# A change to a kernel

A Trainium2 kernel in raw Bass. Each change is traced through the code before it is run; then its result is given, and at the end why.

## The inputs

From the reference program:

~~~python
kernel_name = 'mk_flamingo_gated_d2_seqx_r8_9032a4'
~~~

The reference program's inputs, by name, type and shape:

~~~text
x: float32 [64, 64, 256]
ctx_2048: float32 [64, 64, 256]
g_xattn: float32 [2]
g_ffn: float32 [2]
L0_xattn_Wq: float32 [64, 64]
L0_xattn_bq: float32 [64]
L0_xattn_Wk: float32 [64, 64]
L0_xattn_bk: float32 [64]
L0_xattn_Wv: float32 [64, 64]
L0_xattn_bv: float32 [64]
L0_xattn_Wo: float32 [64, 64]
L0_xattn_bo: float32 [64]
L0_ffn_gate_w: float32 [256, 8]
L0_ffn_w_gate_up: float32 [8, 256, 1024]
L0_ffn_w_down: float32 [8, 512, 256]
L0_ffn_shared_gate_up: float32 [256, 1024]
L0_ffn_shared_down: float32 [512, 256]
L1_xattn_w_input: float32 [8, 32, 32]
L1_xattn_b_input: float32 [8, 32]
L1_xattn_w_a: float32 [8, 32, 32]
L1_xattn_b_a: float32 [8, 32]
L1_xattn_a_param: float32 [256]
L1_ffn_W1: float32 [1024, 256]
L1_ffn_W2: float32 [256, 1024]
L1_ffn_W3: float32 [1024, 256]
~~~

## The kernel

This version passes the check below. Parts that the changes do not touch are left out, as marked.

~~~python
import itertools
import math
from contextlib import ExitStack
import numpy as np
import concourse.bass as bass
from concourse import mybir
F32 = mybir.dt.float32
F32R = mybir.dt.float32r
I32 = mybir.dt.int32
U32 = mybir.dt.uint32
ACT = mybir.ActivationFunctionType
ALU = mybir.AluOpType
AX_X = mybir.AxisListType.X
P = 128
BATCH, CH, D = 64, 64, 256
TILES = BATCH * CH // P
HEADS, DH = 8, 8
UNITS, UH = 4, 4
EXPERTS, FF = 8, 512
FF2 = 1024
GROUP = 512
GT = GROUP // P
GROUPS = BATCH * CH // GROUP
EPS = 1e-5
RING = 4
# ... lines 26 to 55 left out
def attention(nc, dram, x, ident, tanh_gain, first, first_sems):
# ... lines 57 to 61 left out
    with ExitStack() as ctx:
        def sb(name, shape, dt=F32):
            return ctx.enter_context(nc.sbuf_tensor(name, shape, dt))
        def ps(name, shape, dt=F32):
            return ctx.enter_context(nc.psum_tensor(name, shape, dt))
        def sem(name):
            return nc.alloc_semaphore(name)
        w_in = sb("w_in", [P, 5, P])
        w_out = sb("w_out", [P, P])
        bias = sb("bias", [P, 6])
# ... lines 72 to 82 left out
        stats = sb("stats", [P, 6])
# ... lines 84 to 87 left out
        xn = sb("xn", [P, D])
# ... lines 89 to 92 left out
        part = {a: sb(f"{a}_part", [P, 2, D], F32R) for a in "qk"}
# ... lines 94 to 153 left out
        def _(sp):
            rows = dram["x"].rearrange("(n b) c t -> (b c) n t", b=2)
# ... lines 156 to 299 left out
        def _(dve):
# ... lines 301 to 306 left out
            def stats_of(n, c, i, k):
                wait_count(dve, s["stats_done"], n + k)
                dve.wait_ge(x_loaded[(c + k) % RING], 16 * uses(c, i, k))
                nc.vector.bn_stats(stats[:], x_row(n + k)).then_inc(s["stats_raw"], 1)
                dve.wait_ge(s["stats_raw"], n + k + 1)
                wait_count(dve, s["xn_ready"], n + k)
                wait_alone(dve)
                nc.vector.bn_aggr(mean_var[:], stats[:]).then_inc(s["stats_done"], 1)
# ... lines 315 to 337 left out
            def split_max(n, c):
                dve.wait_ge(s["max_taken"], (n + 1) * STEPS)
                wait_count(dve, s["m_turned"], n)
                rows = row_max[c % 2][:].rearrange("p (j v) -> p j v", j=UH)
# ... lines 342 to 370 left out
                last.then_inc(first_sems["stats_raw"], 1)
                dve.wait_ge(first_sems["stats_raw"], 1)
# ... lines 373 to 413 left out
        def _(act):
            act.wait_ge(more_consts_in, 3 * 16)
            nc.scalar.activation(tanh_gain[:], gains[:], ACT.Tanh).then_inc(s["tanh_ready"], 1)
            def body(n, c, i):
                for p in range(STEPS):
# ... lines 419 to 441 left out
                    if p == 6 and there(n, c, -2):
                        act.wait_ge(s["y_projected"], n - 1)
                        act.wait_ge(s["y_free"], n - 1)
                        nc.scalar.activation(y_sb[:], misc[:, 0:D], ACT.Identity, bias=out_bias[:],
                                             scale=tanh_gain[:, 0:1]).then_inc(s["y_taken"], 1)
# ... lines 447 to 457 left out
        def _(pe):
# ... lines 459 to 466 left out
            def scores(c, p):
                r = (c + 1) % RING
                for at in range(2):
                    for half_ in range(2):
                        u, j = (2 * p + at) // UH, (2 * p + at) % UH
                        rows = slice(32 * j, 32 * j + 32)
                        yield (s_ps[p % 2][:, at, half_, :], q_st[r][rows, u, half_ * P:(half_ + 1) * P],
                               k_st[r][rows, u, :])
            def scores_turned(bank, c, k, t):
                r = (c + k) % RING
                for at in range(2):
                    for half_ in range(2):
                        u, j = (2 * t + at) // UH, (2 * t + at) % UH
                        rows = slice(32 * j, 32 * j + 32)
# ... lines 481 to 518 left out
            def use_values(n, c, p):
                k, t = later(p, LAG + 2)
                if there(n, c, k):
                    r, u, half_ = (c + k) % RING, t // 2, t % 2
# ... lines 523 to 616 left out
def experts(nc, dram, x, ident, tanh_gain, xs, ys, result_at, shares, attn, flow, w13, xn_all, w2_parts,
# ... lines 618 to 623 left out
    XT_RING, XN_RING = 3, 4
# ... lines 625 to 627 left out
    with ExitStack() as ctx:
        def sb(name, shape, dt=F32):
            return ctx.enter_context(nc.sbuf_tensor(name + "_moe", shape, dt))
        def ps(name, shape, dt=F32):
            return ctx.enter_context(nc.psum_tensor(name + "_moe", shape, dt))
        def sem(name):
            return nc.alloc_semaphore(name + "_moe")
# ... lines 635 to 638 left out
        stats, mean_var, var_eps, rstd, shift, half = \
# ... lines 640 to 644 left out
        ones = sb("ones", [P, P])
# ... lines 646 to 649 left out
        xn = [xn_all[:, r, :, :] for r in range(XN_RING)]
# ... lines 651 to 672 left out
        both = sb("both", [P, 2, TILES])
# ... lines 674 to 689 left out
        before = sb("before", [P, NT_PAD])
# ... lines 691 to 708 left out
        g_ps = [ps(f"g_ps{r}", [P, GROUP]) for r in range(2)]
        u_ps = [ps(f"u_ps{r}", [P, GROUP]) for r in range(2)]
        y_ps = ps("y_ps", [P, GT, D])
        t_ps = [ps(f"t_ps{r}", [P, GROUP]) for r in range(2)]
# ... lines 713 to 756 left out
        def _(sp):
# ... lines 758 to 783 left out
            def body(n, c, i):
# ... lines 785 to 792 left out
                if there(n, -1):
                    sp.wait_ge(r2["y_taken"], n)
                    rows = ys[(n - 1) * P:n * P, :] if isinstance(n, int) else ys[bass.ds((n - 1) * P, P), :]
# ... lines 796 to 800 left out
        def _(pool):
# ... lines 802 to 813 left out
            def split(p):
                if p < 6:
                    pool.wait_ge(piece_in[p % 2], 16 * (p // 2 + 1))
                else:
                    pool.wait_ge(piece_brought[p % 2], 16 * (p // 2 - 2))
                ring = p // 3 % 3
                nc.gpsimd.tensor_copy(w_all[:, ring, 0, p % 3, :], stage[p % 2][:]).then_inc(s["w_high"], 1)
                pool.wait_ge(s["w_high"], p - 2)
                nc.gpsimd.tensor_tensor(w_all[:, ring, 1, p % 3, :], stage[p % 2][:],
                                        w_all[:, ring, 0, p % 3, :].bitcast(F32), ALU.subtract).then_inc(s["w_split"], 1)
# ... lines 824 to 897 left out
        def _(act):
# ... lines 899 to 904 left out
            def norm_of(j):
# ... lines 906 to 908 left out
                for t in range(GT):
                    last = nc.scalar.activation(xn[j % XN_RING][:, t, :], x[:, GT * j + t, :], ACT.Identity,
                                                bias=shift[:, t:t + 1], scale=rstd[:, t:t + 1])
# ... lines 912 to 996 left out
        def _(dve):
            def stats_of(j):
                for t in range(GT):
                    last = nc.vector.bn_stats(stats[:, t, :], x[:, GT * j + t, :])
                last.then_inc(s["stats_raw"], 1)
                dve.wait_ge(s["stats_raw"], j + 1)
                wait_count(dve, s["eps_added"], j)
                wait_alone(dve)
                for t in range(GT):
                    last = nc.vector.bn_aggr(mean_var[:, t, :], stats[:, t, :])
                last.then_inc(s["stats_done"], 1)
# ... lines 1008 to 1103 left out
            def add(g):
                dve.wait_ge(s["down_done"], CHUNKS * (g + 1))
                rows = x[:, GT * g:GT * g + GT, :]
# ... lines 1107 to 1278 left out
            def body(n, c, i):
# ... lines 1280 to 1295 left out
                if turning(n) is not None:
                    q = turning(n)
                    part = slice(q * GROUP, (q + 1) * GROUP)
# ... lines 1299 to 1324 left out
        def _(pe):
            def turn(j):
                pe.wait_ge(s["xn_ready"], j + 1)
                wait_count(pe, s["lo_taken"], 2 * j)
                wait_count(pe, s["logits_ready"], j)
                wait_count(pe, s["rows_made"], j - 1)
                for kc in range(2):
                    for t in range(GT):
                        last = nc.tensor.transpose(t_ps[kc][:, t * P:(t + 1) * P],
                                                   xn[j % XN_RING][:, t, kc * P:(kc + 1) * P], ident[:])
                    last.then_inc(s["turned"], 1)
# ... lines 1336 to 1489 left out
def gate_and_ffn(nc, dram, x, ident, tanh_gain, ys, result_at, shares, attn, w13, w2, context,
# ... lines 1491 to 1495 left out
    with ExitStack() as ctx:
        def sb(name, shape, dt=F32):
            return ctx.enter_context(nc.sbuf_tensor(name + "_tail", shape, dt))
        def ps(name, shape, dt=F32):
            return ctx.enter_context(nc.psum_tensor(name + "_tail", shape, dt))
        def sem(name):
            return nc.alloc_semaphore(name + "_tail")
# ... lines 1503 to 1507 left out
        ones = sb("ones", [P, 1])
        half = sb("half", [P, GT])
        gate_w = sb("gate_w", [P, 2, 2, P])
        gate_hi = sb("gate_hi", [P, 2, 2, P], F32R)
        gate_lo = sb("gate_lo", [P, 2, 2, P], F32R)
        bias = sb("bias", [P, 2, 2])
        half_bias = sb("half_bias", [P, 2, 2])
        tanh_early = sb("tanh_early", [P, 2])
        a_param = sb("a_param", [P, 2])
        decay = sb("decay", [P, 2])
# ... lines 1518 to 1520 left out
        pooled = sb("pooled", [P, 2, BATCH])
        gathered = [sb(f"gathered{q}", [P, D]) for q in range(GATHERS)]
        stats, mean_var, var_eps, rstd, shift = ({k: sb(f"{name}_{k}", [P, GT, *more]) for k in ("gate", "ffn")}
                                                 for name, more in (("stats", [6]), ("mean_var", [2]), ("var_eps", []),
                                                                    ("rstd", []), ("shift", [])))
        xn = sb("xn", [P, GT, D])
        z_hi = sb("z_hi", [P, 2, GROUP], F32R)
        z_lo = sb("z_lo", [P, 2, GROUP], F32R)
        gated = sb("gated", [P, 2, GROUP])
        tanh_x = sb("tanh_x", [P, 2, GROUP])
        a = sb("a", [P, 2, GROUP])
        rest = sb("rest", [P, 2, GROUP])
        xt_hi = [sb(f"xt_hi{r}", [P, 2, GROUP], F32R) for r in range(2)]
        xt_lo = [sb(f"xt_lo{r}", [P, 2, GROUP], F32R) for r in range(2)]
        silu = [sb(f"silu{r}", [P, GROUP]) for r in range(2)]
        h_all = [sb(f"h_all{r}", [P, GROUP]) for r in range(2)]
        selected = silu[0][:].rearrange("p (n h) -> p n h", h=4)
        g_ps = [ps(f"g_ps{r}", [P, GROUP]) for r in range(2)]
        u_ps = [ps(f"u_ps{r}", [P, GROUP]) for r in range(2)]
        y_ps = ps("y_ps", [P, GT, D])
        t_ps = ps("t_ps", [P, 2, GROUP])
        pool_ps = y_ps[:, 0:2, :].rearrange("p a (h n c) -> p (a h) n c", c=8, n=TILES)
        first_ps = y_ps[:, 2, 0:2 * GT * 8].rearrange("p (h n c) -> p h n c", h=2, c=8)
        small_in, param_in, out_stored = sem("small_in"), sem("param_in"), sem("out_stored")
        context_in = {r: sem(f"context_in{r}") for r in range(CONTEXT_EARLY, GROUPS)}
        gather_in = [sem(f"gather_in{q}") for q in range(GATHERS)]
        s = {name: sem(name) for name in
             "half_set ones_set bias_ready gate_high gate_split softplus_step decay_ready "
# ... lines 1549 to 1555 stand in the diff
                 if 0 <= j < GROUPS for m in ms]
        number = {chunk: n for n, chunk in enumerate(order)}
        def wait_bank(eng, n):
            if n >= 2:
                kind, j, m = order[n - 2]
                if kind == "ffn":
                    eng.wait_ge(s["silu_done"], CHUNKS * j + m + 1)
                    eng.wait_ge(s["product_done"], CHUNKS * j + m + 1)
                else:
                    eng.wait_ge(s["tanh_made"], 4 * j + 2 * m + 2)
        def is_group(j):
            return 0 <= j < GROUPS
        block = ctx.enter_context(nc.Block())
        @block.sync
        def _(sp):
            sp.dma_start(a_param[:], dram["a_param"]).then_inc(param_in, 16)
            rows = dram["ctx_2048"][0:BATCH, :, :].rearrange("(n b) c t -> (b c) n t", b=2)
# ... lines 1573 to 1575 left out
            for r in range(CONTEXT_EARLY, GROUPS):
                sp.dma_start(context[:, GT * r:GT * r + GT, :], rows[:, GT * r:GT * r + GT, :]).then_inc(context_in[r], 16)
            rows = out.rearrange("(n b) c t -> (b c) n t", b=2)
            for g in range(GROUPS):
                sp.wait_ge(s["added"], g + 1)
                sp.dma_start(rows[:, GT * g:GT * g + GT, :], x[:, GT * g:GT * g + GT, :]).then_inc(out_stored, 16)
            sp.wait_ge(out_stored, 16 * GROUPS)
        @block.gpsimd
        def _(pool):
            def gather(j, qs=range(2 * GT)):
                if j >= 2:
                    pool.wait_ge(s["combined"], 2 * GT * (j - 1))
                for q in qs:
                    at, r = GT * j + q % GT, 2 * GT * (j % 2) + q
                    pool.indirect_dma_start(
                        out=gathered[r][:], out_offset=None, in_=ys[:, :],
                        in_offset=bass.IndirectOffsetOnAxis(ap=result_at[:, q // GT, at:at + 1], axis=0))\
                        .then_inc(gather_in[r], 16)
            def rstd_of(k, j):
                pool.wait_ge(norm[k]["stats_done"], j + 1)
                wait_count(pool, norm[k]["shifted"], j)
                wait_count(pool, norm[k]["xn_ready"], j)
                wait_alone(pool)
                nc.gpsimd.tensor_scalar(var_eps[k][:].unsqueeze(2), mean_var[k][:, :, 1:2], EPS, None, ALU.add)\
                    .then_inc(norm[k]["eps_added"], 1)
                pool.wait_ge(norm[k]["eps_added"], j + 1)
                nc.gpsimd.tensor_tensor(rstd[k][:], var_eps[k][:], half[:], ALU.pow).then_inc(norm[k]["rstd_ready"], 1)
            def square(j):
                pool.wait_ge(s["a_done"], 2 * j + 2)
                nc.gpsimd.tensor_scalar(a[:], a[:], 1.0, None, ALU.min).then_inc(s["clipped"], 1)
# ... lines 1606 to 1611 stand in the diff
                per = GROUP // CH
                for kc in range(2):
                    part = a[:, kc, :].rearrange("p (b t) -> p b t", t=CH)
                    last = nc.gpsimd.tensor_tensor(part, part, pooled[:, kc, per * j:per * j + per].unsqueeze(2)
                                                   .to_broadcast([P, per, CH]), ALU.mult)
                last.then_inc(s["scaled"], 1)
            gather(0, [GT * w + t for t in range(GT) for w in range(2)])
# ... lines 1619 to 1629 stand in the diff
            for st in range(GROUPS):
                if is_group(st + 1):
                    square(st + 1)
                if is_group(st + 2):
                    rstd_of("gate", st + 2)
                if is_group(st + 1):
                    scale(st + 1)
                if is_group(st + 3) and st + 3 >= 2:
                    gather(st + 3)
                if is_group(st + 1):
                    rstd_of("ffn", st + 1)
        @block.scalar
        def _(act):
            def norm_of(k, j):
                act.wait_ge(norm[k]["shifted"], j + 1)
# ... lines 1645 to 1651 stand in the diff
                    if j > 0:
                        act.wait_ge(s["second_done"], number["gate", j - 1, 1] + 1)
                    nc.scalar.copy(z_hi[:, kc, :], t_ps[:, kc, :])
                    wait_count(act, s["half_made"], j)
                    nc.scalar.copy(gated[:, kc, :], t_ps[:, kc, :]).then_inc(s["gate_all_taken"], 1)
            def tanhs(j, parts=range(2)):
                wait_count(act, s["y_ready"], j)
                wait_count(act, s["gated_ready"], j)
                for kc in parts:
                    n = number["gate", j, kc]
                    act.wait_ge(s["second_done"], n + 1)
                    nc.scalar.activation(a[:, kc, :], u_ps[n % 2][:], ACT.Tanh, bias=half_bias[:, kc, 1:2],
                                         scale=0.5).then_inc(s["tanh_made"], 1)
                    nc.scalar.activation(tanh_x[:, kc, :], g_ps[n % 2][:], ACT.Tanh, bias=half_bias[:, kc, 0:1],
                                         scale=0.5).then_inc(s["tanh_made"], 1)
            def decays(j):
                act.wait_ge(s["tanh_made"], 4 * j + 4)
                for kc in range(2):
                    nc.scalar.activation(a[:, kc, :], a[:, kc, :], ACT.Exp, bias=decay[:, kc:kc + 1],
                                         scale=decay[:, kc:kc + 1]).then_inc(s["a_done"], 1)
            def root(j):
                act.wait_ge(s["squared"], j + 1)
                nc.scalar.activation(rest[:], rest[:], ACT.Sqrt, bias=ones[:], scale=-1.0).then_inc(s["rooted"], 1)
            def take_ffn(j):
                for kc in range(2):
                    act.wait_ge(s["turned_ffn"], 2 * j + kc + 1)
                    if j >= 2:
                        act.wait_ge(s["second_done"], number["ffn", j - 2, CHUNKS - 1] + 1)
                    nc.scalar.copy(xt_hi[j % 2][:, kc, :], t_ps[:, kc, :]).then_inc(s["hi_taken"], 1)
            def chunk(st, m):
                n = number["ffn", st, m]
                act.wait_ge(s["first_done"], n + 1)
                wait_count(act, s["product_done"], CHUNKS * st + m - 1)
                nc.scalar.activation(silu[m % 2][:], g_ps[n % 2][:], ACT.Silu).then_inc(s["silu_done"], 1)
            def high(st, m):
                n = CHUNKS * st + m
                act.wait_ge(s["product_done"], n + 1)
                wait_count(act, s["down_done"], n + 1 - CHUNKS)
                if n == 0:
                    act.wait_ge(s["pool_made"], 1)
                nc.scalar.copy(h_hi[:, m, :], h_all[m % 2][:]).then_inc(s["hi_done"], 1)
            act.wait_ge(param_in, 16)
            act.wait_ge(s["softplus_step"], 2)
            nc.scalar.activation(u[:], magnitude[:], ACT.Exp, scale=-1.0).then_inc(s["softplus_step"], 1)
            act.wait_ge(s["softplus_step"], 6)
            nc.scalar.activation(logged[:], one_more[:], ACT.Ln).then_inc(s["softplus_step"], 1)
# ... lines 1698 to 1708 stand in the diff
            take_gate(1)
            norm_of("ffn", 0)
            tanhs(1, [0])
            take_ffn(0)
            tanhs(1, [1])
            for st in range(GROUPS):
                for m in range(CHUNKS):
                    chunk(st, m)
                    if m > 0:
                        high(st, m - 1)
                    if m == 0 and is_group(st + 1):
                        decays(st + 1)
                    if m == 2 and is_group(st + 1):
                        root(st + 1)
                    if m == 3 and is_group(st + 2):
                        norm_of("gate", st + 2)
                    if m == 4 and is_group(st + 2):
                        take_gate(st + 2)
                    if m == 6 and is_group(st + 1):
                        norm_of("ffn", st + 1)
                    if m == 7 and is_group(st + 1):
                        take_ffn(st + 1)
                high(st, CHUNKS - 1)
                if is_group(st + 2):
# ... lines 1733 to 1740 stand in the diff
                        dve.wait_ge(s["combined"], 2 * GT * j + t + 1)
                    nc.vector.scalar_tensor_tensor(out=x[:, n, :], in0=gathered[r][:], scalar=shares[:, w, n:n + 1],
                                                   in1=x[:, n, :], op0=ALU.mult, op1=ALU.add).then_inc(s["combined"], 1)
            def combine_first():
                for t in range(GT):
                    for w in range(2):
                        dve.wait_ge(gather_in[GT * w + t], 16)
                        if w == 1:
                            dve.wait_ge(s["combined"], 2 * t + 1)
                        nc.vector.scalar_tensor_tensor(out=x[:, t, :], in0=gathered[GT * w + t][:], scalar=shares[:, w, t:t + 1],
                                                       in1=x[:, t, :], op0=ALU.mult, op1=ALU.add).then_inc(s["combined"], 1)
                    dve.wait_ge(s["combined"], 2 * t + 2)
# ... lines 1753 to 1763 stand in the diff
                else:
                    dve.wait_ge(s["updated"], j + 1)
                for t in range(GT):
                    last = nc.vector.bn_stats(stats[k][:, t, :], x[:, GT * j + t, :])
                last.then_inc(norm[k]["stats_raw"], 1)
                add_stats(k, j)
            def add_stats(k, j):
                dve.wait_ge(norm[k]["stats_raw"], j + 1)
                wait_count(dve, norm[k]["eps_added"], j)
                wait_alone(dve)
                for t in range(GT):
                    last = nc.vector.bn_aggr(mean_var[k][:, t, :], stats[k][:, t, :])
                last.then_inc(norm[k]["stats_done"], 1)
            def shift_of(k, j):
                dve.wait_ge(norm[k]["rstd_ready"], j + 1)
                wait_count(dve, norm[k]["xn_ready"], j)
                nc.vector.scalar_tensor_tensor(out=shift[k][:].unsqueeze(2), in0=mean_var[k][:, :, 0:1], scalar=-1.0,
                                               in1=rstd[k][:].unsqueeze(2), op0=ALU.mult, op1=ALU.mult)\
                    .then_inc(norm[k]["shifted"], 1)
            def low_gate(j, parts=range(2)):
                for kc in parts:
                    dve.wait_ge(s["gate_all_taken"], 2 * j + kc + 1)
                    nc.vector.tensor_tensor(z_lo[:, kc, :], gated[:, kc, :], z_hi[:, kc, :].bitcast(F32), ALU.subtract)\
                        .then_inc(s["gate_lo_taken"], 1)
            def low_ffn(j):
                for kc in range(2):
                    dve.wait_ge(s["hi_taken"], 2 * j + kc + 1)
                    nc.vector.tensor_tensor(xt_lo[j % 2][:, kc, :], t_ps[:, kc, :], xt_hi[j % 2][:, kc, :].bitcast(F32),
                                            ALU.subtract).then_inc(s["lo_taken"], 1)
            def use_gate(j):
                dve.wait_ge(s["tanh_made"], 4 * j + 4)
                dve.wait_ge(s["gate_all_taken"], 2 * j + 2)
                nc.vector.scalar_tensor_tensor(out=gated[:], in0=tanh_x[:], scalar=1.0, in1=gated[:],
                                               op0=ALU.add, op1=ALU.mult).then_inc(s["gated_ready"], 1)
            def make_y(j):
                dve.wait_ge(s["rooted"], j + 1)
                dve.wait_ge(s["gated_ready"], j + 1)
                nc.vector.scalar_tensor_tensor(out=rest[:], in0=gated[:], scalar=0.5, in1=rest[:],
                                               op0=ALU.mult, op1=ALU.mult).then_inc(s["half_made"], 1)
                dve.wait_ge(s["half_made"], j + 1)
                dve.wait_ge(s["scaled"], j + 1)
                nc.vector.tensor_tensor(rest[:], rest[:], a[:], ALU.add).then_inc(s["y_ready"], 1)
            def update(j):
                dve.wait_ge(s["turned_back"], 2 * j + 2)
                rows = x[:, GT * j:GT * j + GT, :]
                nc.vector.scalar_tensor_tensor(out=rows, in0=t_ps[:].rearrange("p a (t d) -> p (a t) d", d=D),
                                               scalar=tanh_gain[:, 2:3], in1=rows, op0=ALU.mult, op1=ALU.add)\
                    .then_inc(s["updated"], 1)
# ... lines 1812 to 1824 left out
            def add(g):
                dve.wait_ge(s["down_done"], CHUNKS * (g + 1))
                rows = x[:, GT * g:GT * g + GT, :]
                nc.vector.scalar_tensor_tensor(out=rows, in0=y_ps[:], scalar=tanh_gain[:, 3:4], in1=rows,
                                               op0=ALU.mult, op1=ALU.add).then_inc(s["added"], 1)
            def softplus():
# ... lines 1831 to 1857 left out
                nc.vector.tensor_scalar(decay[:], result[:], -4.0, None, ALU.mult).then_inc(s["decay_ready"], 1)
            softplus()
            dve.wait_ge(small_in, 48)
            nc.vector.tensor_scalar(half_bias[:], bias[:], 0.5, None, ALU.mult).then_inc(s["bias_ready"], 1)
            nc.vector.tensor_copy(gate_hi[:], gate_w[:]).then_inc(s["gate_high"], 1)
            dve.wait_ge(s["gate_high"], 1)
            nc.vector.tensor_tensor(gate_lo[:], gate_w[:], gate_hi[:].bitcast(F32), ALU.subtract)\
                .then_inc(s["gate_split"], 1)
            def select_pooled(k):
                sums, first, n = (first_ps, 0, GT) if k == 0 else (pool_ps[:, :, GT:TILES, :], GT, TILES - GT)
                chosen = selected[:, 2 * 2 * first:2 * 2 * (first + n), :]
                dve.wait_ge(s["pool_made"], k + 1)
                nc.vector.tensor_tensor(chosen.rearrange("p (h m) c -> p h m c", h=2), sums.rearrange("p h n (b c) -> p h (n b) c", c=4),
                                        head_mask[:].unsqueeze(1).unsqueeze(1).to_broadcast([P, 2, 2 * n, 4]), ALU.mult)\
                    .then_inc(s["pool_selected"], 1)
                dve.wait_ge(s["pool_selected"], k + 1)
                nc.vector.tensor_reduce(pooled[:, :, 2 * first:2 * (first + n)], chosen.rearrange("p (h m) c -> p h m c", h=2), AX_X, ALU.add)\
                    .then_inc(s["pooled_ready"], 1)
# ... lines 1876 to 1890 stand in the diff
            low_gate(1, [1])
            select_pooled(1)
            low_ffn(0)
            for st in range(GROUPS):
                for m in range(CHUNKS):
                    product(st, m)
                    if m > 0:
                        low(st, m - 1)
                    if m == 0 and is_group(st + 2):
                        combine(st + 2, 0)
                    if m == 1 and is_group(st - 1):
                        add(st - 1)
                    if m == 1 and is_group(st + 2):
                        combine(st + 2, 1)
                    if m == 2 and is_group(st + 2):
                        stats_of("gate", st + 2)
                    if m == 2 and is_group(st + 1):
                        use_gate(st + 1)
                    if m == 3 and is_group(st + 2):
                        shift_of("gate", st + 2)
                    if m == 3 and is_group(st + 1):
                        make_y(st + 1)
                    if m == 4 and is_group(st + 2):
                        low_gate(st + 2)
                    if m == 5 and is_group(st + 1):
                        update(st + 1)
                        stats_of("ffn", st + 1)
                    if m == 6 and is_group(st + 1):
                        shift_of("ffn", st + 1)
                    if m == 7 and is_group(st + 1):
                        low_ffn(st + 1)
                low(st, CHUNKS - 1)
# ... lines 1923 to 1928 stand in the diff
                    if j == 1:
                        pe.wait_ge(s["updated"], 1)
                    wait_count(pe, s["lo_taken"], 2 * (j - 1))
                else:
                    pe.wait_ge(s["updated"], j + 1)
                    if j == 0:
                        pe.wait_ge(s["gate_all_taken"], 4)
                for kc in range(2):
                    for t in range(GT):
                        last = nc.tensor.transpose(t_ps[:, kc, t * P:(t + 1) * P], xn[:, t, kc * P:(kc + 1) * P], ident[:])
                    last.then_inc(s["turned_" + k], 1)
            def turn_back(j):
                pe.wait_ge(s["y_ready"], j + 1)
                if j == 0:
                    pe.wait_ge(s["gate_all_taken"], 2)
                elif is_group(j + 1):
                    pe.wait_ge(s["gate_all_taken"], 2 * j + 4)
                else:
                    pe.wait_ge(s["lo_taken"], 2 * j)
                for t in range(GT):
                    for kc in range(2):
                        last = nc.tensor.transpose(t_ps[:, t // 2, t % 2 * D + kc * P:t % 2 * D + (kc + 1) * P],
                                                   rest[:, kc, t * P:(t + 1) * P], ident[:])
                    if t % 2 == 1:
                        last.then_inc(s["turned_back"], 1)
            def gates(j, parts=range(2)):
                for kc in parts:
                    n = number["gate", j, kc]
                    pe.wait_ge(s["gate_lo_taken"], 2 * j + kc + 1)
                    wait_bank(pe, n)
                    for bank, gate, done in ((g_ps, 0, "first_done"), (u_ps, 1, "second_done")):
                        for t, (w, xt) in enumerate(((gate_hi, z_hi), (gate_lo, z_hi), (gate_hi, z_lo))):
                            last = nc.tensor.matmul(bank[n % 2][:], w[:, kc, gate, :], xt[:, kc, :],
                                                    start=(t == 0), stop=(t == 2))
                        last.then_inc(s[done], 1)
            def products(st, m):
# ... lines 1965 to 1967 left out
                for bank, base, done in ((g_ps, 0, "first_done"), (u_ps, FF2, "second_done")):
                    at = base + m * P
                    for t, (kc, w, b) in enumerate((kc, w, b) for kc in range(2)
                                                   for w, b in ((w13_hi, 0), (w13_lo, 0), (w13_hi, 1))):
                        last = nc.tensor.matmul(bank[n % 2][:], w[:, kc, at:at + P], xt[b][:, kc, :],
                                                start=(t == 0), stop=(t == 5))
                    last.then_inc(s[done], 1)
            def down(g, m):
                pe.wait_ge(s["lo_done"], CHUNKS * g + m + 1)
                if m == 0:
                    wait_count(pe, s["added"], g)
                for t in range(GT):
                    for b, (h, w) in enumerate(((h_hi, w2_hi), (h_hi, w2_lo), (h_lo, w2_hi))):
                        last = nc.tensor.matmul(y_ps[:, t, :], h[:, m, t * P:(t + 1) * P], w[:, m * D:(m + 1) * D],
# ... lines 1982 to 2009 stand in the diff
                for m in range(CHUNKS):
                    products(st, m)
                    if m == 5 and is_group(st + 1):
                        turn_back(st + 1)
                    if m == 7 and is_group(st + 1) and not is_group(st + 2):
                        turn("ffn", st + 1)
                    if m >= 2:
                        if st == 0 and m == 2:
                            pe.wait_ge(s["pooled_ready"], 2)
                        down(st, m - 2)
                    if m < 2 and is_group(st - 1):
                        down(st - 1, CHUNKS - 2 + m)
                    if m == 4 and is_group(st + 2):
                        turn("gate", st + 2)
# ... lines 2024 to 2029 left out
def program(nc, dram, out):
    with ExitStack() as ctx:
        x = ctx.enter_context(nc.sbuf_tensor("x_sb", [P, TILES, D], F32))
        ident = ctx.enter_context(nc.sbuf_tensor("ident", [P, P], F32))
        tanh_gain = ctx.enter_context(nc.sbuf_tensor("tanh_gain", [P, 4], F32))
# ... lines 2035 to 2038 left out
        ys = nc.dram_tensor("sorted_results", (TILES_MAX * P, D), F32, kind="Internal").ap()
        with ExitStack() as ahead:
            ahead.enter_context(nc.sbuf_tensor("below_first", [P, EXPERTS_BELOW], F32))
# ... lines 2042 to 2046 left out
        with ExitStack() as early:
            def sb(name, shape):
                return early.enter_context(nc.sbuf_tensor(name + "_moe", shape, F32R))
# ... lines 2050 to 2054 left out
        xn_all = ctx.enter_context(nc.sbuf_tensor("xn_moe", [P, 4, GT, D], F32))
        with nc.sbuf_tensor("context_last", [P, TILES, D], F32) as context:
# ... lines 2057 to 2061 left out
def layouts(a):
# ... lines 2063 to 2074 left out
    out = {
# ... lines 2076 to 2082 left out
        "bias": np.stack([bq[ch_of], bq[swap], bk[ch_of], bk[swap], bo[plain], bv[np.tile(paired, 2)]], 1),
# ... lines 2084 to 2099 left out
    for gate, w in enumerate((a["L1_xattn_w_input"], a["L1_xattn_w_a"])):
# ... lines 2101 to 2119 left out
def kernel(**inputs):
# ... lines 2121 to 2124 left out
    dram = {name: nc.dram_tensor(f"in_{name}", v.shape, mybir.dt.from_np(v.dtype), kind="ExternalInput").ap()
# ... lines 2126 to 2128 left out
    done = run_bass_kernel_spmd(nc, [{f"in_{name}": v for name, v in arrays.items()}], core_ids=[0])
    return done.results[0]["out"]
~~~

## The check

Each version is built for the chip and then run in the instruction-level simulator with its race detector on. The run must end, and the outputs must be finite and agree with the reference within bounds. A version can fail by a data race, a semaphore race, a deadlock, NaN or inf, wrong values, a read of memory that it has not written, or a refusal by the build. The simulator fills memory that was never written with NaN and refuses most reads of bytes that still belong to an earlier tile.

## Change 1, to the kernel above

~~~diff
--- before.py
+++ after.py
@@ -1549,7 +1549,9 @@
              "pool_made pool_selected pooled_ready combined "
              "turned_gate turned_ffn turned_back gate_all_taken gate_lo_taken hi_taken lo_taken "
              "tanh_made a_done clipped squared scaled rooted gated_ready half_made y_ready updated "
-             "first_done second_done silu_done product_done hi_done lo_done down_done added".split()}
+             "first_done second_done silu_done product_done hi_done lo_done down_done added "
+             "gate_hi_taken first_clipped first_squared first_scaled first_rooted first_half first_y first_updated".split()}
+        tile_xn = {k: sem("tile_xn_" + k) for k in ("gate", "ffn")}
         norm = {k: {name: sem(name + "_" + k) for name in
                     "stats_raw stats_done eps_added rstd_ready shifted xn_ready".split()} for k in ("gate", "ffn")}
         order = [(kind, j, m) for st in STEPS for kind, j, ms in (("ffn", st, range(CHUNKS)), ("gate", st + 2, range(2)))
@@ -1606,6 +1608,13 @@
                 pool.wait_ge(s["clipped"], j + 1)
                 wait_count(pool, s["turned_back"], 2 * j)
                 nc.gpsimd.tensor_tensor(rest[:], a[:], a[:], ALU.mult).then_inc(s["squared"], 1)
+            def scale_first(kc):
+                per = GROUP // CH
+                pool.wait_ge(s["pooled_ready"], 1)
+                pool.wait_ge(s["squared" if kc else "first_squared"], 1)
+                part = a[:, kc, :].rearrange("p (b t) -> p b t", t=CH)
+                nc.gpsimd.tensor_tensor(part, part, pooled[:, kc, 0:per].unsqueeze(2).to_broadcast([P, per, CH]), ALU.mult)\
+                    .then_inc(s["scaled" if kc else "first_scaled"], 1)
             def scale(j):
                 pool.wait_ge(s["pooled_ready"], min(j, 1) + 1)
                 pool.wait_ge(s["squared"], j + 1)
@@ -1619,11 +1628,12 @@
             nc.gpsimd.memset(half[:], -0.5).then_inc(s["half_set"], 1)
             nc.gpsimd.memset(ones[:], 1.0).then_inc(s["ones_set"], 1)
             pool.wait_ge(s["half_set"], 1)
-            gather(1, range(0, 3))
+            gather(1, range(0, 2))
             rstd_of("gate", 0)
-            gather(1, range(3, 2 * GT))
+            gather(1, range(2, 2 * GT))
+            scale_first(0)
             rstd_of("gate", 1)
-            scale(0)
+            scale_first(1)
             gather(2, range(0, 4))
             rstd_of("ffn", 0)
             gather(2, range(4, 2 * GT))
@@ -1645,7 +1655,31 @@
                 for t in range(GT):
                     last = nc.scalar.activation(xn[:, t, :], x[:, GT * j + t, :], ACT.Identity,
                                                 bias=shift[k][:, t:t + 1], scale=rstd[k][:, t:t + 1])
+                    if j == 0 and t < GT - 1:
+                        last.then_inc(tile_xn[k], 1)
                 last.then_inc(norm[k]["xn_ready"], 1)
+            def take_first_gate():
+                for kc in range(2):
+                    act.wait_ge(s["turned_gate"], kc + 1)
+                    nc.scalar.copy(z_hi[:, kc, :], t_ps[:, kc, :]).then_inc(s["gate_hi_taken"], 1)
+                for kc in range(2):
+                    nc.scalar.copy(gated[:, kc, :], t_ps[:, kc, :]).then_inc(s["gate_all_taken"], 1)
+            def first_gates():
+                for kc in range(2):
+                    act.wait_ge(s["second_done"], number["gate", 0, kc] + 1)
+                    nc.scalar.activation(a[:, kc, :], u_ps[kc][:], ACT.Tanh, bias=half_bias[:, kc, 1:2],
+                                         scale=0.5).then_inc(s["tanh_made"], 1)
+                    act.wait_ge(s["tanh_made"], kc + 1)
+                    nc.scalar.activation(a[:, kc, :], a[:, kc, :], ACT.Exp, bias=decay[:, kc:kc + 1],
+                                         scale=decay[:, kc:kc + 1]).then_inc(s["a_done"], 1)
+                for kc in range(2):
+                    act.wait_ge(s["first_done"], number["gate", 0, kc] + 1)
+                    nc.scalar.activation(tanh_x[:, kc, :], g_ps[kc][:], ACT.Tanh, bias=half_bias[:, kc, 0:1],
+                                         scale=0.5).then_inc(s["tanh_made"], 1)
+                for kc in range(2):
+                    act.wait_ge(s["squared" if kc else "first_squared"], 1)
+                    nc.scalar.activation(rest[:, kc, :], rest[:, kc, :], ACT.Sqrt, bias=ones[:], scale=-1.0)\
+                        .then_inc(s["rooted" if kc else "first_rooted"], 1)
             def take_gate(j):
                 for kc in range(2):
                     act.wait_ge(s["turned_gate"], 2 * j + kc + 1)
@@ -1698,11 +1732,10 @@
             act.wait_ge(s["bias_ready"], 1)
             act.wait_ge(s["decay_ready"], 1)
             act.wait_ge(s["ones_set"], 1)
+            nc.scalar.activation(tanh_early[:], half_bias[:, 0, :], ACT.Tanh)
             norm_of("gate", 0)
-            take_gate(0)
-            tanhs(0)
-            decays(0)
-            root(0)
+            take_first_gate()
+            first_gates()
             norm_of("gate", 1)
             act.wait_ge(s["bias_ready"], 1)
             nc.scalar.activation(tanh_early[:], half_bias[:, 0, :], ACT.Tanh)
@@ -1733,8 +1766,8 @@
                     tanhs(st + 2)
         @block.vector
         def _(dve):
-            def combine(j, w):
-                for t in range(GT):
+            def combine(j, w, ts=range(GT)):
+                for t in ts:
                     n, r = GT * j + t, 2 * GT * (j % 2) + GT * w + t
                     dve.wait_ge(gather_in[r], 16 * (j // 2 + 1))
                     if w == 1:
@@ -1753,11 +1786,35 @@
                     last = nc.vector.bn_stats(stats["gate"][:, t, :], x[:, t, :])
                 last.then_inc(norm["gate"]["stats_raw"], 1)
                 add_stats("gate", 0)
-            def square_first():
-                dve.wait_ge(s["a_done"], 2)
-                nc.vector.tensor_scalar(a[:], a[:], 1.0, None, ALU.min).then_inc(s["clipped"], 1)
-                dve.wait_ge(s["clipped"], 1)
-                nc.vector.tensor_tensor(rest[:], a[:], a[:], ALU.mult).then_inc(s["squared"], 1)
+            def square_first(kc):
+                clipped, squared = ("clipped", "squared") if kc else ("first_clipped", "first_squared")
+                dve.wait_ge(s["a_done"], kc + 1)
+                nc.vector.tensor_scalar(a[:, kc, :], a[:, kc, :], 1.0, None, ALU.min).then_inc(s[clipped], 1)
+                dve.wait_ge(s[clipped], 1)
+                nc.vector.tensor_tensor(rest[:, kc, :], a[:, kc, :], a[:, kc, :], ALU.mult).then_inc(s[squared], 1)
+            def low_first_gate():
+                for kc in range(2):
+                    dve.wait_ge(s["gate_hi_taken"], kc + 1)
+                    nc.vector.tensor_tensor(z_lo[:, kc, :], t_ps[:, kc, :], z_hi[:, kc, :].bitcast(F32), ALU.subtract)\
+                        .then_inc(s["gate_lo_taken"], 1)
+            def first_y():
+                dve.wait_ge(s["gated_ready"], 1)
+                for kc in range(2):
+                    rooted, half_, scaled, y = ("rooted", "half_made", "scaled", "y_ready") if kc else \
+                        ("first_rooted", "first_half", "first_scaled", "first_y")
+                    dve.wait_ge(s[rooted], 1)
+                    nc.vector.scalar_tensor_tensor(out=rest[:, kc, :], in0=gated[:, kc, :], scalar=0.5, in1=rest[:, kc, :],
+                                                   op0=ALU.mult, op1=ALU.mult).then_inc(s[half_], 1)
+                    dve.wait_ge(s[half_], 1)
+                    dve.wait_ge(s[scaled], 1)
+                    nc.vector.tensor_tensor(rest[:, kc, :], rest[:, kc, :], a[:, kc, :], ALU.add).then_inc(s[y], 1)
+            def first_update():
+                for b in range(2):
+                    dve.wait_ge(s["turned_back"], b + 1)
+                    rows = x[:, 2 * b:2 * b + 2, :]
+                    nc.vector.scalar_tensor_tensor(out=rows, in0=t_ps[:, b, :].rearrange("p (t d) -> p t d", d=D),
+                                                   scalar=tanh_gain[:, 2:3], in1=rows, op0=ALU.mult, op1=ALU.add)\
+                        .then_inc(s["updated" if b else "first_updated"], 1)
             def stats_of(k, j):
                 if k == "gate":
                     dve.wait_ge(s["combined"], 2 * GT * (j + 1))
@@ -1876,15 +1933,22 @@
             combine_first()
             shift_of("gate", 0)
             select_pooled(0)
-            low_gate(0)
             combine(1, 0)
-            combine(1, 1)
-            stats_of("gate", 1)
+            low_first_gate()
+            for t in range(GT):
+                combine(1, 1, [t])
+                dve.wait_ge(s["combined"], 3 * GT + t + 1)
+                last = nc.vector.bn_stats(stats["gate"][:, t, :], x[:, GT + t, :])
+                if t == 2:
+                    square_first(0)
+            last.then_inc(norm["gate"]["stats_raw"], 1)
+            add_stats("gate", 1)
+            square_first(1)
             use_gate(0)
-            square_first()
             shift_of("gate", 1)
-            make_y(0)
-            update(0)
+            first_y()
+            first_update()
+            dve.wait_ge(s["first_updated"], 1)
             stats_of("ffn", 0)
             low_gate(1, [0])
             shift_of("ffn", 0)
@@ -1923,6 +1987,40 @@
             add(GROUPS - 1)
         @block.tensor
         def _(pe):
+            def turn_first(k):
+                if k == "ffn":
+                    pe.wait_ge(s["updated"], 1)
+                    pe.wait_ge(s["gate_all_taken"], 4)
+                for t in range(GT):
+                    if t < GT - 1:
+                        pe.wait_ge(tile_xn[k], t + 1)
+                    else:
+                        pe.wait_ge(norm[k]["xn_ready"], 1)
+                    for kc in range(2):
+                        last = nc.tensor.transpose(t_ps[:, kc, t * P:(t + 1) * P], xn[:, t, kc * P:(kc + 1) * P], ident[:])
+                        if t == GT - 1:
+                            last.then_inc(s["turned_" + k], 1)
+            def turn_first_back():
+                for kc in range(2):
+                    if kc == 0:
+                        pe.wait_ge(s["first_y"], 1)
+                        pe.wait_ge(s["gate_all_taken"], 2)
+                    else:
+                        pe.wait_ge(s["y_ready"], 1)
+                    for t in range(GT):
+                        last = nc.tensor.transpose(t_ps[:, t // 2, t % 2 * D + kc * P:t % 2 * D + (kc + 1) * P],
+                                                   rest[:, kc, t * P:(t + 1) * P], ident[:])
+                        if kc == 1 and t % 2 == 1:
+                            last.then_inc(s["turned_back"], 1)
+            def first_gates():
+                for bank, gate, done in ((u_ps, 1, "second_done"), (g_ps, 0, "first_done")):
+                    for kc in range(2):
+                        pe.wait_ge(s["gate_hi_taken"], kc + 1)
+                        nc.tensor.matmul(bank[kc][:], gate_hi[:, kc, gate, :], z_hi[:, kc, :], start=True, stop=False)
+                        nc.tensor.matmul(bank[kc][:], gate_lo[:, kc, gate, :], z_hi[:, kc, :], start=False, stop=False)
+                        pe.wait_ge(s["gate_lo_taken"], kc + 1)
+                        nc.tensor.matmul(bank[kc][:], gate_hi[:, kc, gate, :], z_lo[:, kc, :], start=False, stop=True)\
+                            .then_inc(s[done], 1)
             def turn(k, j):
                 pe.wait_ge(norm[k]["xn_ready"], j + 1)
                 if k == "gate":
@@ -1982,28 +2080,30 @@
                                                 start=(m == 0 and b == 0 and t % 2 == 0),
                                                 stop=(m == CHUNKS - 1 and b == 2), skip_group_check=True)
                 last.then_inc(s["down_done"], 1)
-            def add_up(groups):
+            def add_up(groups, ts=range(GT)):
                 for j in groups:
                     if j == 0:
                         pe.wait_ge(context_early, 16 * CONTEXT_EARLY)
                     elif j >= CONTEXT_EARLY:
                         pe.wait_ge(context_in[j], 16)
-                    for n in range(GT * j, GT * j + GT):
+                    for n in (GT * j + t for t in ts):
                         for half_ in range(2):
                             last = nc.tensor.matmul((first_ps if j == 0 else pool_ps)[:, half_, n, :],
                                                     context[:, n, half_ * P:(half_ + 1) * P],
                                                     attn[:, n, half_, :], start=True, stop=True)
-                    if j in (0, GROUPS - 1):
+                    if j in (0, GROUPS - 1) and GT - 1 in ts:
                         last.then_inc(s["pool_made"], 1)
             add_up(range(0, 5))
             pe.wait_ge(s["gate_split"], 1)
-            turn("gate", 0)
-            gates(0)
-            add_up(range(5, GROUPS))
-            turn_back(0)
+            turn_first("gate")
+            first_gates()
+            add_up(range(5, GROUPS - 1))
+            turn_first_back()
+            add_up([GROUPS - 1], range(0, 2))
             turn("gate", 1)
+            add_up([GROUPS - 1], range(2, GT))
             gates(1, [0])
-            turn("ffn", 0)
+            turn_first("ffn")
             gates(1, [1])
             for st in range(GROUPS):
                 pe.wait_ge(s["lo_taken"], 2 * st + 2)
~~~

### Trace

1. The diff, hunk by hunk.
- Names: eight new semaphores in `s`, plus `tile_xn` for gate and ffn.
- Pool: `scale_first(kc)`; gather(1) split 0-1 / 2-7; `scale_first(0)` before `rstd_of("gate", 1)`, `scale_first(1)` after it, in place of `scale(0)`.
- Act: `norm_of` increments `tile_xn` for j=0; `take_first_gate`, `first_gates`; an early write of `tanh_early`.
- DVE: `combine` takes `ts`; per-half `square_first`, `low_first_gate`, `first_y`, `first_update`; reordered prologue.
- PE: `turn_first`, `turn_first_back`, `first_gates`; `add_up` takes `ts`.

2. Are the group-0 totals kept for later waits? `tanh_made`: 2 from u, 2 from g = 4. `a_done` 2. `gate_all_taken` 2. `gate_lo_taken` 2. `turned_gate` 2, both at t=3. `turned_back` 2, at kc=1, t=1 and t=3. `clipped`, `squared`, `scaled`, `rooted`, `half_made`, `y_ready`, `updated` get 1 each, from kc or b = 1. `first_done` and `second_done` get 2 each. `xn_ready` 1, `stats_raw` gate 2 after group 1. `pool_made`: `add_up(range(0,5))` gives 1 at j=0; `add_up([7], range(0,2))` has GT-1=3 not in ts, none; range(2,4) gives the second. The totals agree.

3. `take_first_gate` and `low_first_gate`. Act copies `z_hi` 0 and 1 (`gate_hi_taken` 1, 2), then `gated` 0 and 1. DVE reads `t_ps[:, kc]` after `gate_hi_taken >= kc+1`. One `t_ps` half is 512 fp32, one bank. While DVE reads bank 0 at `gate_hi_taken`=1, Act copies bank 1; afterwards Act reads bank 0 for `gated` and DVE may read bank 0 or 1. Can ScalarE and VectorE read one bank at once? The Trainium skill's PSUM page says read against read of two engines on one bank and quadrant raises PSUM_COLLISION on silicon. In the starting code `low_gate` reads `gated` in SBUF after `gate_all_taken`, keeping DVE off the bank; the new code makes DVE read `t_ps` itself.

4. Is that overlap ordered by any line? Act's chain: z_hi0 → z_hi1 → gated0 → gated1. DVE's low0 starts after z_hi0, low1 after z_hi1. After z_hi1, gated0 (bank 0) and low1 (bank 1) can run together on different banks; low0 (bank 0) can run with z_hi1 (bank 1). But if DVE arrives late, after `combine(1, 0)`, low0 on bank 0 may meet gated0 on bank 0. Nothing holds gated0 for `gate_lo_taken`: `take_first_gate` has no such wait. And gated1 on bank 1 may meet low1. So an unordered same-bank pair exists. `low_ffn` shows the contrast: it reads `t_ps` after `hi_taken`, and `take_ffn` makes a single Act copy per half, with no Act read in parallel. Whether a reported conflict counts two reads is the question for step 9; as two reads the values themselves have no writer between them.

5. Is `t_ps` overwritten before those reads? `turn_first_back` writes `t_ps` after `first_y` and `gate_all_taken >= 2`. `first_y` needs `gated_ready`, issued by DVE after `low_first_gate`, and the chain a_done ← second_done ← `gate_lo_taken` 2. Reads are ordered before. `turn("gate",1)` waits on lines partly left out in the visible start (`xn_ready` 2, then `if j == 1: updated 1`). `updated` comes after both updates on DVE, with b=0 first; `first_updated` is not waited by PE, but `updated`'s instruction follows `first_updated`'s in DVE. DVE is strict FIFO, and completion of the earlier is implied only if in-order completion is recognised. `turn("gate",1)` then `lo_taken` ≥ 0 writes both banks of `t_ps`, bank 0 read by update b=0. The DVE pipeline is in order, so `updated` at 1 follows b=0's completion.

6. PE `first_gates`: banks `u_ps[kc]`, `g_ps[kc]`. `number["gate",0,kc]` must be 0 and 1; `order` starts from gate groups if STEPS starts at -2, matching the former `wait_bank` with n<2. Act reads `u_ps[0]` after `second_done` 1 while PE is on `u_ps[1]`; distinct tensors, 2 KiB each. The next user, `gates(1,[0])`, has n=2 and `wait_bank`: order[0] is ("gate",0,0), wait `tanh_made >= 4*0+0+2 = 2`. In the old code tanh_made 2 meant u0 and g0 read. Now the increments run u0, u1, g0, g1, so 2 means u0 and u1. Is `g_ps[0]` still unread when PE writes it? `gates(1,[0])` first waits `gate_lo_taken >= 3`, from `low_gate(1,[0])`, on DVE after `first_y`, which follows `use_gate(0)`, whose wait is `tanh_made >= 4`. That closes it. `gates(1,[1])` is n=3, wait 4, and later in the same order.

7. Reads and writes of `a`, `rest`, `tanh_x`. Act tanh→Exp waits `tanh_made` kc+1: kc=0, 1; kc=1, 2; each met only by that tanh. `square_first(0)` waits `a_done` 1, writes `a[:,0]`, `rest[:,0]`; `scale_first(0)` waits `first_squared` and `pooled_ready` 1, multiplies `a[:,0]`. Sqrt on `rest[:,0]` waits `first_squared`; `rest` write first read here. DVE `first_y` waits `first_rooted`, `first_scaled`. `tanhs(1)` writes `a` after `wait_count(y_ready, 1)`; `first_y`'s kc=0 add is earlier in DVE. `square_first(1)`: `clipped` 1. `first_update` b=0 reads `t_ps` bank 0 at `turned_back` 1, while PE writes bank 1's t=2,3; t//2 keeps banks apart, and the kc=0 transposes precede. A kc=0 and kc=1 transpose go to distinct 128-column pieces. Later `stats_of("ffn",0)` waits `first_updated` 1 and `updated` 1.

8. `norm_of("gate",0)` with `tile_xn`: PE reads `xn[:, t]` at t+1, last at `xn_ready` 1. `norm_of("gate",1)` rewrites `xn`; its wait lines are left out at the start, but Act passes `turned_gate` 2 first. ffn group 0: `tile_xn["ffn"]` similarly, with gate-1 `xn` protected as before. Deadlock: DVE before `square_first(0)` needs gathers of group 1 up to slot 4+2, issued by pool before `scale_first(0)`; the slot 7 gather is before it too. `add_stats("gate",1)` needs `eps_added` 1, done. Pool `rstd_of("gate",1)` needs `stats_done` 2 and `xn_ready` 1. DVE then `square_first(1)`; pool `scale_first(1)`. PE `turn_first_back` needs `first_y`: Act sqrt, DVE; no PE dependence. `select_pooled(0)` needs `pool_made` 1, issued early. `pool_ps` lives in `y_ps`, `pool_made` 2 before `gates(1,[0])`. `combine(1,1,[t])` waits combined 8+t+1; the bn_stats wait is 3*GT+t+1 = 13+t, the right count. Its `stats` buffer: gate-0 bn_aggr read it, and the DVE waited? `bn_stats` for t=0 overwrites `stats["gate"]`; the shift_of wait on `rstd_ready` 1 implies `stats_done` 1. The write of `tanh_early` twice: Act to Act, and between the two `first_gates` waits on Act's own later `tanh_made`; its input was ready at `bias_ready`.

9. Remaining: step 4. In the simulator, would gated0 and low0 overlap? DVE does `combine(1,0)` only after gathers 0-3; pool issues gathers 2-7 after `rstd_of("gate",0)`. Act's z_hi copies come after norm and transposes, several microseconds later, yet a DMA gather also takes time. low1 begins at z_hi1's end or after low0; low0 is bank 0 during z_hi1, and gated0 starts right after z_hi1. low0 and z_hi1 are of like length, so low0's tail can meet gated0, and low1 can meet gated1 on bank 1. The check names races, and two reads write nothing; the starting code offers no same-bank two-engine read to settle whether it is flagged. The skill describes it as a hardware error between unordered reads.

10. Forecast. Counters, banks against PE writes, and halves of `a` and `rest` close. The riskiest access is `low_first_gate` reading `t_ps` beside the `gated` copies of `take_first_gate`, with no line ordering them; both are reads of one bank by two engines, a pair the skill counts as a collision. A bank conflict is the expected first failure.

Verdict before the run: it fails with a data race (chance of passing: 34 in 100).

### Result

The version failed with a data race.

~~~text
PsumBankConflict: PSUM bank conflict (core 0): DVE READ(t_ps_tail) and the earlier Activation READ(t_ps_tail) both use PSUM bank 6, partitions 0-31, and nothing orders them: the earlier instruction is Activation instruction #1135 and engine DVE is only synchronized with Activation instructions through #1133.
Prior Instruction I-13686 : ACT TensorCopy out=[dt.float32@gated_tail_set:[[1024, 128], [1, 512]]] in=[dt.float32@t_ps_tail_set:[[1024, 128], [1, 512]]]  update:S[gate_all_taken_tail]++1
Current Instruction I-14445 : DVE TensorTensor wait:S[gate_hi_taken_tail]>=1 out=[dt.float32r@z_lo_tail_set:[[1024, 128], [1, 512]]] in=[dt.float32@t_ps_tail_set:[[1024, 128], [1, 512]], dt.float32@z_hi_tail_set:[[1024, 128], [1, 512]]] op=AluOpType.subtract  update:S[gate_lo_taken_tail]++1
~~~

## Trying a fix

Step 4 found it: `low0` is the `DVE READ(t_ps_tail)`, `gated0` is Activation instruction #1135, and DVE, waiting only on `gate_hi_taken`, is synchronized through #1133. Each `gated` copy needs the matching `gate_lo_taken`; ordering Act there keeps the early `z_lo` and covers bank 1's pair.

~~~diff
--- before.py
+++ after.py
@@ -1664,4 +1664,5 @@
                     nc.scalar.copy(z_hi[:, kc, :], t_ps[:, kc, :]).then_inc(s["gate_hi_taken"], 1)
                 for kc in range(2):
+                    act.wait_ge(s["gate_lo_taken"], kc + 1)
                     nc.scalar.copy(gated[:, kc, :], t_ps[:, kc, :]).then_inc(s["gate_all_taken"], 1)
             def first_gates():
~~~

Each half is now read by Act, then DVE, then Act, with a semaphore between every pair. The new wait can close no cycle: `low_first_gate` needs only `gate_hi_taken` and group 1's first gathers, all issued without the `gated` copies. Counts are unchanged, and `use_gate` and `turn_first_back` still wait for both copies. The remaining risk is a second fault in the reordered prologue or in a left-out helper such as `wait_alone`. Chance of passing: 84 in 100.

The patched version passed the check.

The run confirms that the added wait removes the reported pair; bank 1's pair, unnamed in any message, now has the same order (not run on a chip). It cures the fault and keeps the early `z_lo`. It gives up the overlap of each `gated` copy with the subtract on its own bank; the first `gated` copy may still run beside the second subtract, which reads the other bank. "needs only" in the forecast is too narrow: `select_pooled(0)`, with its wait `dve.wait_ge(s["pool_made"], k + 1)`, also precedes `low_first_gate`. That closes no cycle.

## Why change 1 failed

The deciding rule is that two engines may not access one PSUM bank and quadrant unordered, even when both only read. It comes from the PSUM page of the Trainium skill, and the check enforces it. Before the change, `low_gate` read `gated` in SBUF after `gate_all_taken`, so that subtract stayed off `t_ps`. On a chip, overlapping ScalarE and VectorE reads raise PSUM_COLLISION and mostly return wrong data.

The trace in hindsight. The forecast was right, and step 4 decided it. Step 9 left open whether two reads are flagged; the message settles that they are. Step 8 is false where it says the wait lines of `norm_of` are left out: its one wait, `act.wait_ge(norm[k]["shifted"], j + 1)`, is printed. Step 8 also overstates that `first_y` has no PE dependence: it rests on PE's `first_gates` through `a_done` and `tanh_made`, but those matmuls come earlier in PE's own order, so no cycle arises. Step 6 assumed the start of `STEPS`, whose definition is not printed, and step 9 guessed at durations. Step 5 calls the waits of `turn` partly left out, but they are printed in the listing. The verdict did not rest on these points, and the patched version passed.

To carry over. When a consumer is moved from an SBUF copy to the PSUM tile itself, check every other engine's read of that bank and quadrant, not only its writes, for a wait that orders the two.
